# A change to a kernel

A Trainium2 kernel in raw Bass. Each change is traced through the code before it is run; then its result is given, and at the end why.

## The inputs

From the reference program:

~~~python
kernel_name = 'mk_gnn_resnorm_d1_gnn_r32_53ad30'
_drawn_inputs = setup_inputs
def setup_inputs(seed: int=0):
    np.random.seed(seed)
    _w = jnp.asarray
    def _rec_inputs():
        import jax
        import jax.numpy as jnp
        _gk = jax.random.key(seed)
        x = -0.0005121 + 1.001 * jax.random.normal(jax.random.fold_in(_gk, 1), (3125, 64), jnp.float32)
        _s = jax.random.randint(jax.random.fold_in(_gk, 2), (25000,), 0, 3125, jnp.int32)
        _d = jax.random.randint(jax.random.fold_in(_gk, 3), (25000,), 0, 3125, jnp.int32)
        _loop = jnp.arange(3125, dtype=jnp.int32)
        src = jnp.concatenate([_s, _d, _loop])
        dst = jnp.concatenate([_d, _s, _loop])
        _o = jnp.argsort(dst, stable=True)
        src = src[_o]
        dst = dst[_o]
        edge_weight1 = 0.000614103 + 0.999867 * jax.random.normal(jax.random.fold_in(_gk, 12), (53125, 1), jnp.float32)
        return (x, src, dst, edge_weight1)
    x, src, dst, edge_weight1 = _rec_inputs()
    def _L0_gnn_setup():
        import jax, jax.numpy as jnp
        import numpy as np
        N_NODES = 50000
        N_EDGES = 25000
        IN_C, HID_C, OUT_C = (64, 128, 64)
        def _mp_layer(x, src, dst, edge_attr, W, b):
            n = x.shape[0]
            loops = jnp.arange(n, dtype=src.dtype)
            src2 = jnp.concatenate([src, loops])
            dst2 = jnp.concatenate([dst, loops])
            ea2 = jnp.concatenate([edge_attr, jnp.zeros((n, edge_attr.shape[1]), dtype=edge_attr.dtype)], axis=0)
            x_i = x[dst2]
            x_j = x[src2]
            msg = jnp.concatenate([x_i, x_j, ea2], axis=1) @ W + b
            agg = jax.ops.segment_sum(msg, dst2, num_segments=n)
            return jax.nn.relu(agg)
        key = jax.random.key(seed)
        k = jax.random.split(key, 8)
        x = jax.random.normal(k[0], (N_NODES, IN_C), dtype=jnp.float32)
        edge_index = jax.random.randint(k[1], (2, N_EDGES), 0, N_NODES, dtype=jnp.int64)
        edge_attr = jax.random.normal(k[2], (N_EDGES, 1), dtype=jnp.float32)
        s1 = 1.0 / np.sqrt(2 * IN_C + 1)
        s2 = 1.0 / np.sqrt(2 * HID_C + 1)
        W1 = jax.random.uniform(k[3], (2 * IN_C + 1, HID_C), jnp.float32, -s1, s1)
        b1 = jax.random.uniform(k[4], (HID_C,), jnp.float32, -s1, s1)
        W2 = jax.random.uniform(k[5], (2 * HID_C + 1, OUT_C), jnp.float32, -s2, s2)
        b2 = jax.random.uniform(k[6], (OUT_C,), jnp.float32, -s2, s2)
        return {'x': x, 'edge_index': edge_index, 'edge_attr': edge_attr, 'W1': W1, 'b1': b1, 'W2': W2, 'b2': b2}
    _L0_gnn_all = _L0_gnn_setup()
    _L0_gnn_in = {k: v for k, v in _L0_gnn_all.items() if k in ('W1', 'b1', 'W2', 'b2')}
    del _L0_gnn_all
    return {'x': x, 'src': src, 'dst': dst, 'edge_weight1': edge_weight1, 'L0_gnn_W1': _L0_gnn_in['W1'], 'L0_gnn_b1': _L0_gnn_in['b1'], 'L0_gnn_W2': _L0_gnn_in['W2'], 'L0_gnn_b2': _L0_gnn_in['b2']}
def setup_inputs(seed=0):
    import zlib
    import numpy as np
    out = dict(_drawn_inputs(seed))
    spreads = {}
    factors = {}
    for name, (base, spread) in spreads.items():
        noise = np.random.default_rng([zlib.crc32(name.encode()), seed]).standard_normal(out[name].shape)
        drawn = base * np.exp(spread * noise) if base else spread * noise
        out[name] = jnp.asarray(drawn.astype(out[name].dtype))
    for name, factor in factors.items():
        out[name] = (out[name] * factor).astype(out[name].dtype)
    return out
~~~

## The kernel

This version passes the check below. Parts that the changes do not touch are left out, as marked.

~~~python
import concourse.bass as bass
from concourse import mybir
from contextlib import ExitStack
FP32 = mybir.dt.float32
BF16 = mybir.dt.bfloat16
I32 = mybir.dt.int32
FP16 = mybir.dt.float16
ALU = mybir.AluOpType
ACT = mybir.ActivationFunctionType
AX = mybir.AxisListType
N = 3125
C = 64
HID = 128
Q = 125
G = N // Q
EPS = 1e-5
SLOTS = 128
LOOPS = 5
WD = 5
K = N // WD
J = K // Q
PW = 3 * C
XC = C + 1
XW = 3 * XC
WINDOWS = G * G
SET = 8
NSETS = -(-WINDOWS // SET)
EP = 3
EPILOGUES = tuple((a, min(a + EP, G)) for a in range(0, G, EP))
LEAD = 4
KEY_BLOCK = {1: 7, 2: 22, 3: 38, 4: 48}
SUM_SET = {0: 10, 1: 17, 2: 29, 3: 45, 4: 54}
TURN = (18, 25, 32, 41, 50, 60, 69, 78, 82)
def set_size(k):
    return min(SET, WINDOWS - k * SET)
def last_set(g):
    return (g * G + G - 1) // SET
def turn_block(i):
    return TURN[i]
def last_set_block(g):
    return (g * G + G - 1) // SET
XA = 12
KB = 12
VROWS = EP * KB
VFROM = 128 - VROWS
VHALF = 64
ROUND = 12582912.0
LIFT = 64.0
CODE = 128.0
MID = N // 2
BATCHES = ((0, 6), (6, 12), (12, 16), (16, 19), (19, 22), (22, 25))
def gnn(nc, x, x_tiles, dst, edges, edge_attr, W1, b1, W2, b2, out, E):
    EC = E // Q
    BG = max(b - a for a, b in BATCHES)
    with ExitStack() as ctx:
        def sb(name, shape, dt):
            return ctx.enter_context(nc.sbuf_tensor(name, shape, dt))
        def pb(name, shape, dt):
            return ctx.enter_context(nc.psum_tensor(name, shape, dt))
        def sem(name):
            return ctx.enter_context(nc.semaphore(name))
        se_dram = nc.dram_tensor("se_scratch", [N], FP32, kind="Internal").ap()
# ... lines 63 to 68 left out
        iota2 = sb("iota2", [128, SLOTS, 2], BF16)
        thr_neg = sb("thr_neg", [Q, J], FP32)
        x_nat = sb("x_nat", [Q, G, C], FP32)
        base = sb("base", [Q, G, C], FP32)
        se = sb("se", [Q, G], FP32)
        se_rest = sb("se_rest", [Q, G, 2], FP32)
        stats_flat = sb("stats", [Q, VFROM + G * KB], BF16)
        stats = stats_flat[:, VFROM:VFROM + G * KB].rearrange("p (g k) -> p g k", g=G)
        adj = sb("adj", [128, G * G * Q + 1], BF16)
        adj4 = adj[:, 0:G * G * Q].rearrange("p (g h e) -> p g h e", g=G, h=G)
        still = adj[:, 4 * G * Q:4 * G * Q + 512]
        assert 4 * G >= (LEAD + 3) * SET
        free = [G * G * Q]
        def tail(shape, dt):
            n = 1
            for s in shape[1:]:
                n *= s
            n *= 2 if dt in (FP32, I32) else 1
            free[0] -= n + n % 2
            ap = adj[0:shape[0], free[0] - free[0] % 2:free[0] - free[0] % 2 + n]
            free[0] -= free[0] % 2
            if dt is not BF16:
                ap = ap.bitcast(dt)
            if len(shape) == 3:
                ap = ap.rearrange("p (a b) -> p a b", a=shape[1])
            return ap
        se_w = tail([Q, J, WD], FP32)
        se_junk = tail([Q, J * WD, SLOTS], BF16)
        attrs = tail([Q, J, SLOTS], FP32)
        d_f = tail([Q, J, SLOTS], FP32)
        off_idx = tail([Q, J], I32)
        sums_group = free[0] // (G * Q)
        pairs = tail([Q, J, 2 * SLOTS], I32)
        q_f = tail([Q, J, SLOTS], FP32)
        lo_f = tail([Q, J, SLOTS], FP32)
        hi_f = tail([Q, J, SLOTS], FP32)
        m_f = tail([Q, J, SLOTS], FP32)
        key_f = tail([Q, J, SLOTS], FP32)
        assert free[0] // (G * Q) > 5 * (J - 2) + 2
        x_rest = tail([Q, G, C], FP32)
        dst_rows = tail([Q, EC + 2], I32)
        rows16 = tail([Q, EC + 1], FP16)
        edge_of = tail([Q, J, 2], FP32)
        block_of = tail([Q, J], FP32)
        row16 = tail([Q, J, EC + 1], FP16)
        iota5 = tail([Q, Q], FP16)
        thr_mid = tail([Q, J], FP32)
        past = tail([Q, J, Q], FP16)
        pick = tail([Q, J, Q], FP16)
        brows = tail([128, HID], FP32)
        brest = tail([128, 2, HID], FP32)
        bpart = tail([128, 3, HID], BF16)
        junk = tail([Q, J, EC], BF16)
        cnt2 = tail([Q, J], FP32)
        assert free[0] // (G * Q) > 5 and sums_group > 5 * (J - 1) + 2
        keys = sb("keys", [128, WINDOWS, 2], BF16)
        keyl, keyr = keys[:, :, 0], keys[:, :, 1]
        oh = [sb(f"oh{s}", [128, SET, Q, 2], BF16) for s in range(3)]
        x3_flat = sb("x3", [Q, G * XW + 1], BF16)
        x3 = x3_flat[:, 0:G * XW].rearrange("p (g c) -> p g c", g=G)
        z3 = sb("z3", [Q, G, PW], BF16)
        u = [sb(f"u{s}", [Q, EP, 2 * C + 1], FP32) for s in range(2)]
        vt = sb("vt", [128, Q], BF16)
        turn = sb("turn", [128, EP * Q], FP32)
        turn_last = oh[1][:, :, :, :].rearrange("p a b c -> p (a b c)").bitcast(FP32)
        def flat(i):
            return turn_last if i == len(EPILOGUES) - 1 else turn[:, :]
        used = [0]
        def late(shape):
            n = 2
            for d in shape[1:]:
                n *= d
            ap = x3_flat[:, used[0]:used[0] + n].bitcast(FP32)
            used[0] += n
            if len(shape) == 3:
                ap = ap.rearrange("p (a b) -> p a b", a=shape[1])
            return ap
# ... lines 146 to 162 left out
        acc = [pb(f"acc{s}", [128, 512], FP32) for s in range(2)]
        epb = pb("epb", [128, 2, 512], FP32)
        def z_cols(n):
            return epb[0:Q, 0, 0:n * 2 * C].rearrange("p (m c) -> p m c", c=2 * C)
        def bank2(g):
            s = g % 6
            return pset[s // 2][:, s % 2, 0:PW] if s < 4 else acc[5 - s][:, 0:PW]
        MW = C + 2
        BANK_GROUPS = 512 // MW
        NBANK = -(-G // BANK_GROUPS)
        gz_dram = nc.dram_tensor("gz_scratch", [N, C], FP32, kind="Internal").ap()
# ... lines 174 to 176 left out
        free[0] = G * G * Q
# ... lines 178 to 215 left out
        xnat_in = [sem("xnat_in0"), sem("xnat_in1")]
# ... lines 217 to 231 left out
        dist_ready = sem("dist_ready")
        keyt_done = sem("keyt_done")
# ... lines 234 to 241 left out
        sech = sem("se_chain")
        se_parts = sem("se_parts")
        se_ready = sem("se_ready")
        dch = sem("dve_chain")
        oh_ready = sem("oh_ready")
        built = sem("built")
        evac = sem("evac")
        loops_ready = sem("loops_ready")
        zeros_ready = sem("zeros_ready")
        hi_ready = sem("hi_ready")
        rest_ready = sem("rest_ready")
        mid_ready = sem("mid_ready")
        acc_done = sem("acc_done")
        acc_read = sem("acc_read")
        u_ready = sem("u_ready")
        t_ready = sem("t_ready")
        ut_ready = sem("ut_ready")
        h_ready = sem("h_ready")
        ht_ready = sem("ht_ready")
        zp_ready = sem("zp_ready")
        z3_ready = sem("z3_ready")
# ... lines 263 to 269 left out
        def _(gp):
# ... lines 271 to 290 left out
            gp.iota(pairs[:, :, 2 * (SLOTS - LOOPS):2 * SLOTS].rearrange("p j (e t) -> p j e t", t=2),
                    [[Q * WD, J], [1, WD], [0, 2]], base=0, channel_multiplier=WD).then_inc(loops_ready, 1)
            gp.memset(vt[:, :], 0.0).then_inc(zeros_ready, 1)
            gp.memset(bw[:, :, :], 0.0).then_inc(zeros_ready, 1)
            gp.memset(stats_flat[:, 0:VFROM], 0.0).then_inc(zeros_ready, 1)
            gp.memset(x3[:, :, C:XC], 1.0).then_inc(consts, 1)
            gp.memset(x3[:, :, XC + C:2 * XC], 0.0).then_inc(consts, 1)
            gp.memset(x3[:, :, 2 * XC + C:3 * XC], 0.0).then_inc(consts, 1)
            def gather_edges(j):
                gp.wait_ge(off_ready, j + 1)
                gp.indirect_dma_start(pairs[:, j, 0:2 * (SLOTS - LOOPS)], None, edges,
                                      bass.IndirectOffsetOnAxis(off_idx[:, j:j + 1], 0)).then_inc(pairs_in[j], 16)
            def gather_attrs(j):
                gp.indirect_dma_start(attrs[:, j, 0:SLOTS - LOOPS], None, edge_attr,
                                      bass.IndirectOffsetOnAxis(off_idx[:, j:j + 1], 0)).then_inc(attrs_in[j], 16)
# ... lines 306 to 313 left out
            def split_sums(j):
# ... lines 315 to 318 left out
                gp.wait_ge(se_in[j], 16)
                gp.tensor_copy(s0, v.unsqueeze(2).broadcast_to(wide)).then_inc(sech, 1)
                gp.wait_ge(sech, 4 * j + 1)
                gp.tensor_tensor(r[:, :, 0], v, s0[:, :, 0], ALU.subtract).then_inc(sech, 1)
                gp.wait_ge(sech, 4 * j + 2)
                gp.tensor_copy(s1, r[:, :, 0:1].broadcast_to(wide)).then_inc(sech, 1)
                gp.wait_ge(sech, 4 * j + 3)
                gp.tensor_tensor(r[:, :, 1], r[:, :, 0], s1[:, :, 0], ALU.subtract).then_inc(sech, 1)
                gp.wait_ge(sech, 4 * j + 4)
                gp.tensor_copy(s2, r[:, :, 1:2].broadcast_to(wide)).then_inc(se_parts, 1)
            for j in range(J):
                split_sums(j)
            gp.wait_ge(flag_ready, 1)
            missed = gp.value_load(flag[0:1, 0:1], min_val=0, max_val=1)
            with gp.If(missed):
                gp.wait_ge(o_out[0], 16 * ((len(BATCHES) + 1) // 2))
                gp.wait_ge(o_out[1], 16 * (len(BATCHES) // 2))
                gp.memset(g_free[:, 0:1], 0.0).then_inc(g_sems["base_ready"], 1)
                gp.memset(g_free[:, 1:2], 0.0).then_inc(g_sems["z_stored"], 16)
# ... lines 338 to 358 left out
        def _(dve):
            chain = [0]
            def link(ins):
                chain[0] += 1
                ins.then_inc(dch, 1)
                dve.wait_ge(dch, chain[0])
            dve.memset(still, 0.0).then_inc(still_ready, 1)
            dve.wait_ge(dst_in, 16)
            dve.wait_ge(pick_consts, 2)
            dve.tensor_tensor(edge_of, dst_rows[:, 0:2].unsqueeze(1).broadcast_to([Q, J, 2]),
                              block_of.unsqueeze(2).broadcast_to([Q, J, 2]), ALU.subtract).then_inc(pickch, 1)
            dve.wait_ge(pickch, 1)
            def pick_row(j):
                dve.tensor_scalar(past[:, j, :], iota5, edge_of[:, j, 1:2], None, ALU.is_gt).then_inc(pickch, 1)
                dve.wait_ge(pickch, j + 2)
                dve.scalar_tensor_tensor(out=pick[:, j, :], in0=iota5, scalar=edge_of[:, j, 0:1],
                                         in1=past[:, j, :], op0=ALU.is_gt, op1=ALU.subtract).then_inc(pick_ready, 1)
            def row_bank(j):
                return pset[j // 2][0:Q, j % 2, :] if j < 4 else epb[0:Q, 0, :]
            def offset(j):
                if j == 0:
                    dve.wait_ge(rows_done, 1)
                    row = row_bank(0)
                else:
                    dve.wait_ge(rows_copied, j)
                    row = row16[:, j, :]
                link(dve.tensor_scalar(junk[:, j, :], row[:, 0:EC], thr_mid[:, j:j + 1], None, ALU.is_lt, ALU.add,
                                       accum_out=cnt2[:, j:j + 1]))
                dve.scalar_tensor_tensor(out=off_idx[:, j:j + 1], in0=row[:, EC:EC + 1], scalar=float(EC),
                                         in1=cnt2[:, j:j + 1], op0=ALU.mult, op1=ALU.add).then_inc(off_ready, 1)
            pick_row(0)
            pick_row(1)
# ... lines 391 to 396 left out
            def key_distances(j):
                dve.wait_ge(pairs_in[j], 16)
                dve.wait_ge(loops_ready, 2)
                dve.tensor_scalar(d_f[:, j, :], pairs[:, j, 1::2], thr_neg[:, j:j + 1], None, ALU.add)
                link(dve.tensor_scalar(q_f[:, j, :], pairs[:, j, 0::2], -float(Q // 2), 1.0 / Q, ALU.add, ALU.mult))
            def key_tiles(j):
                link(dve.tensor_scalar(hi_f[:, j, :], q_f[:, j, :], ROUND, LIFT - ROUND, ALU.add, ALU.add))
            def key_sums(j):
                link(dve.scalar_tensor_tensor(out=m_f[:, j, :], in0=d_f[:, j, :], scalar=1.0 / WD, in1=hi_f[:, j, :],
                                              op0=ALU.mult, op1=ALU.add))
                dve.tensor_tensor(lo_f[:, j, :], q_f[:, j, :], hi_f[:, j, :], ALU.subtract)
                dve.scalar_tensor_tensor(out=key_f[:, j, :], in0=d_f[:, j, :], scalar=float(WD - 1), in1=m_f[:, j, :],
                                         op0=ALU.is_le, op1=ALU.mult).then_inc(key_ready, 1)
            def attr_sums(j, r0, r1):
                dve.wait_ge(attrs_in[j], 16)
                for r in range(r0, r1):
                    dve.scalar_tensor_tensor(out=se_junk[:, j * WD + r, :], in0=d_f[:, j, :], scalar=float(r),
                                             in1=attrs[:, j, :], op0=ALU.is_equal, op1=ALU.mult,
                                             accum_out=se_w[:, j, r:r + 1]).then_inc(se_ready, 1)
            def onehots(k):
                n = set_size(k)
                if k >= 3:
                    dve.wait_ge(built, k - 2)
                dve.tensor_tensor(
                    out=oh[k % 3][:, 0:n, :, :],
                    in0=iota2[:, 0:Q, :].unsqueeze(1).broadcast_to([128, n, Q, 2]),
                    in1=keys[:, k * SET:k * SET + n, :].unsqueeze(2).broadcast_to([128, n, Q, 2]),
                    op=ALU.is_equal).then_inc(oh_ready, 1)
            def rest_of_x(i, a, b):
                dve.wait_ge(xs_ready, i + 1)
                dve.tensor_tensor(x_rest[:, a:b, :], x_nat[:, a:b, :], x3[:, a:b, 0:C], ALU.subtract).then_inc(xs_rest, 1)
            def low_of_x(i, a, b):
                dve.wait_ge(xm_ready, i + 1)
                dve.tensor_tensor(x3[:, a:b, 2 * XC:2 * XC + C], x_rest[:, a:b, :], x3[:, a:b, XC:XC + C], ALU.subtract)\
                   .then_inc(xl_ready, 1)
            def bias_rest(k):
                before = brows[VHALF:128, :] if k == 0 else brest[VHALF:128, k - 1, :]
                dve.wait_ge(bp_ready, k + 1)
                dve.tensor_tensor(brest[VHALF:128, k, :], before, bpart[VHALF:128, k, :], ALU.subtract).then_inc(br_ready, 1)
            def reduce_sums(g):
                i, m = divmod(g, EP)
                dve.wait_ge(acc_done, g + 1)
                if i >= 2 and m == 0:
                    dve.wait_ge(t_ready, i - 1)
                dve.tensor_reduce(u[i % 2][:, m, C:2 * C + 1], acc[g % 2][0:Q, 0:XW].rearrange("p (t c) -> p c t", t=3), AX.X, ALU.add)\
                   .then_inc(acc_read, 1)
            def z_rest(i):
                a, b = EPILOGUES[i]
                n = b - a
                dve.wait_ge(hi_ready, i + 1)
                dve.tensor_tensor(u[i % 2][:, 0:n, 0:C], z_cols(n)[:, :, 0:C], z3[:, a:b, 0:C], ALU.subtract)\
                   .then_inc(rest_ready, 1)
            def z_low(i):
                a, b = EPILOGUES[i]
                dve.wait_ge(mid_ready, i + 1)
                dve.tensor_tensor(z3[:, a:b, 2 * C:3 * C], u[i % 2][:, 0:b - a, 0:C], z3[:, a:b, C:2 * C], ALU.subtract)\
                   .then_inc(z3_ready, 1)
            rest_of_x(0, 0, XA)
            key_distances(0)
# ... lines 456 to 468 left out
            for k in range(5, NSETS):
# ... lines 470 to 477 left out
                for j in range(1, J):
                    if k == KEY_BLOCK[j] + 2:
                        dve.wait_ge(dist_ready, j)
                        key_tiles(j)
                    if k == KEY_BLOCK[j] + 3:
# ... lines 483 to 485 left out
                        attr_sums(j, k - SUM_SET[j], k - SUM_SET[j] + 1)
                for g in range(G):
                    if k == last_set_block(g) + 6:
                        reduce_sums(g)
                for i in range(len(EPILOGUES)):
                    if k == turn_block(i) + 9:
                        z_rest(i)
                    if k == turn_block(i) + 14:
                        z_low(i)
            last = len(EPILOGUES) - 1
            reduce_sums(G - 2)
            z_low(last - 2)
            fc = [0]
            def fpost(ins):
                fc[0] += 1
                ins.then_inc(fch, 1)
            def flink(ins):
                fpost(ins)
                dve.wait_ge(fch, fc[0])
            def base_of(a, b):
                def over(t):
                    return t.unsqueeze(2).broadcast_to([Q, b - a, C])
                def along(k):
                    return b2w2[:, k:k + 1, :].broadcast_to([Q, b - a, C])
                late_part = f_t[:, 0:b - a, :]
                dve.tensor_tensor(base[:, a:b, :], base[:, a:b, :], along(0), ALU.add)
                flink(dve.tensor_tensor(late_part, over(se[:, a:b]), along(1), ALU.mult))
                flink(dve.tensor_tensor(base[:, a:b, :], base[:, a:b, :], over(stats[:, a:b, 0]), ALU.mult))
                flink(dve.tensor_tensor(base[:, a:b, :], base[:, a:b, :], late_part, ALU.add))
            reduce_sums(G - 1)
            dve.wait_ge(b2_in, 16 * 2)
            for j in range(J):
                dve.wait_ge(se_in[j], 16)
            base_of(0, BATCHES[1][1])
            base_of(BATCHES[1][1], BATCHES[2][1])
            z_rest(last - 1)
            z_low(last - 1)
            z_rest(last)
            z_low(last)
            dve.tensor_reduce(deg_sum[:, :], stats[:, :, 0], AX.X, ALU.add).then_inc(deg_ready, 1)
            na = 0
            for i, (a, b) in enumerate(BATCHES):
# ... lines 528 to 579 left out
            with dve.If(missed):
                dve.wait_ge(o_out[0], 16 * ((len(BATCHES) + 1) // 2))
                dve.wait_ge(o_out[1], 16 * (len(BATCHES) // 2))
                chain = [0]
                def link(ins):
                    chain[0] += 1
                    ins.then_inc(g_sems["fin"], 1)
                    dve.wait_ge(g_sems["fin"], chain[0])
                dve.wait_ge(g_sems["consts"], 3)
                dve.wait_ge(g_sems["loaded"], 16 * 6)
                for layer in range(2):
# ... lines 591 to 603 left out
                    if layer == 0:
                        with dve.Fori(0, G) as g:
                            dve.wait_ge(g_sems["base_ready"], g + 1)
                            dve.tensor_scalar(g_v[:, 0:1], g_sum[:, bass.ds(g, 1), C + 1], 1.0, None, ALU.add)\
                               .then_inc(g_sems["u_ready"], 1)
                            dve.tensor_copy(g_v[:, 1:2], g_sum[:, bass.ds(g, 1), C])
                            dve.tensor_tensor(g_u[:, C:2 * C].unsqueeze(1), g_sum[:, bass.ds(g, 1), 0:C],
                                              x_nat[:, bass.ds(g, 1), :], ALU.add)
                            dve.wait_ge(g_sems["u_ready"], 2 * g + 1)
                            dve.tensor_scalar(g_u[:, 0:C].unsqueeze(1), x_nat[:, bass.ds(g, 1), :], g_v[:, 0:1], None, ALU.mult)\
                               .then_inc(g_sems["u_ready"], 1)
                            dve.wait_ge(g_sems["zs_ready"], g + 1)
                            dve.scalar_tensor_tensor(out=g_t1, in0=epb[0:Q, 0, C:2 * C], scalar=g_v[:, 0:1],
                                                     in1=g_zs[:, 0:C], op0=ALU.mult, op1=ALU.add).then_inc(g_sems["t1_ready"], 1)
                dve.wait_ge(g_sems["base_ready"], G + 1)
                bc = lambda t: t[:, :].unsqueeze(2).broadcast_to([Q, G, C])
# ... lines 620 to 637 left out
        def _(act):
            act.preload_act_table_set("natural_log_exp_and_others")
            act.wait_ge(dst_in, 16)
            act.activation(rows16[:, 0:EC], dst_rows[:, 2:EC + 2], ACT.Copy, bias=-float(MID)).then_inc(rowsf_ready, 1)
            def copy_row(j):
                act.wait_ge(rows_done, j + 1)
                row = pset[j // 2][0:Q, j % 2, :] if j < 4 else epb[0:Q, 0, :]
                act.activation(row16[:, j, :], row[:, 0:EC + 1], ACT.Copy).then_inc(rows_copied, 1)
            copy_row(1)
            copy_row(2)
            def cast_bias(k):
                if k == 0:
                    act.wait_ge(b_in, 16 * 2 * EP)
                else:
                    act.wait_ge(br_ready, k)
                act.activation(bpart[VHALF:128, k, :], brows[VHALF:128, :] if k == 0 else brest[VHALF:128, k - 1, :], ACT.Copy).then_inc(bp_ready, 1)
            def cast_x(i, a, b):
                act.wait_ge(xnat_in[i], 16)
                act.activation(x3[:, a:b, 0:C], x_nat[:, a:b, :], ACT.Copy).then_inc(xs_ready, 1)
            def cast_middle_x(i, a, b):
                act.wait_ge(xs_rest, i + 1)
                act.activation(x3[:, a:b, XC:XC + C], x_rest[:, a:b, :], ACT.Copy).then_inc(xm_ready, 1)
            cast_x(0, 0, XA)
            for j in range(3, J):
# ... lines 662 to 664 left out
            def copy_keys(bank, j):
                act.wait_ge(keyt_done, j + 1)
                act.activation(keyl[:, j * Q:(j + 1) * Q], bank[:, 0:Q], ACT.Copy, scale=float(Q),
                               bias=float(Q // 2) + Q * LIFT + CODE)
                act.activation(keyr[:, j * Q:(j + 1) * Q], bank[:, Q:2 * Q], ACT.Copy, scale=float(WD),
                               bias=CODE - WD * LIFT).then_inc(keys_ready, 1)
            copy_keys(acc[0][:, 0:2 * Q], 0)
            cast_bias(1)
            def distances(j):
                act.wait_ge(pairs_in[j], 16)
                act.wait_ge(loops_ready, 2)
                act.wait_ge(pick_consts, 4)
                act.activation(d_f[:, j, :], pairs[:, j, 1::2], ACT.Identity, bias=thr_neg[:, j:j + 1])
                act.activation(q_f[:, j, :], pairs[:, j, 0::2], ACT.Copy, scale=1.0 / Q, bias=-float(Q // 2) / Q)\
                   .then_inc(dist_ready, 1)
            def evacuate(k):
                w, end = k * SET, k * SET + set_size(k)
                if w <= sums_group * G < end:
                    for j in range(J):
                        act.wait_ge(se_out[j], 16)
                if w <= 6 * G < end:
                    act.wait_ge(bw_in, 16 * 3 * EP)
                act.wait_ge(built, k + 1)
                rows = pset[k % 2][0:Q, :, :].rearrange("p b (w c) -> p (b w) c", c=128)
                while w < end:
                    g, i = divmod(w, G)
                    n = min(end - w, G - i)
                    ins = act.activation(adj4[0:Q, g, :, i * WD:(i + n) * WD].rearrange("p h (w e) -> p h w e", e=WD),
                                         rows[:, w - k * SET:w - k * SET + n, 0:WD * G].rearrange("p w (h e) -> p h w e", h=G),
                                         ACT.Copy)
                    w += n
                ins.then_inc(evac, 1)
            def scale_x(i):
                a, b = EPILOGUES[i]
                for s in xnat_in:
                    act.wait_ge(s, 16)
                act.wait_ge(acc_read, b)
                if i >= 2:
                    act.wait_ge(z3_ready, i - 1)
                act.activation(stats[:, a:b, 0:3], u[i % 2][:, 0:b - a, 2 * C:2 * C + 1].broadcast_to([Q, b - a, 3]), ACT.Copy)
                for m in range(b - a):
                    ins = act.activation(u[i % 2][:, m, 0:C], x_nat[:, a + m, :], ACT.Copy, scale=u[i % 2][:, m, 2 * C:2 * C + 1])
                ins.then_inc(u_ready, 1)
            def copy_turned(i):
                n = (EPILOGUES[i][1] - EPILOGUES[i][0]) * Q
                act.wait_ge(t_ready, i + 1)
                if i == 0:
                    act.wait_ge(zeros_ready, 2)
                act.activation(flat(i)[:, 0:n], epb[:, 0, 0:n], ACT.Copy)
                act.activation(vt[VHALF:128, :], epb[VHALF:128, 1, 0:Q], ACT.Copy).then_inc(ut_ready, 1)
            def copy_hidden(i):
                n = (EPILOGUES[i][1] - EPILOGUES[i][0]) * Q
                act.wait_ge(h_ready, i + 1)
                act.activation(flat(i)[:, 0:n], epb[:, 0, 0:n], ACT.Relu).then_inc(ht_ready, 1)
            def cast_high(i):
                a, b = EPILOGUES[i]
                act.wait_ge(zp_ready, i + 1)
                act.activation(base[:, a:b, :], z_cols(b - a)[:, :, C:2 * C], ACT.Copy)
                act.activation(z3[:, a:b, 0:C], z_cols(b - a)[:, :, 0:C], ACT.Copy).then_inc(hi_ready, 1)
            def cast_middle(i):
                a, b = EPILOGUES[i]
                act.wait_ge(rest_ready, i + 1)
                act.activation(z3[:, a:b, C:2 * C], u[i % 2][:, 0:b - a, 0:C], ACT.Copy).then_inc(mid_ready, 1)
            evacuate(0)
            cast_x(1, XA, G)
            for k in range(1, LEAD):
                evacuate(k)
            cast_middle_x(1, XA, G)
            for b in range(NSETS):
                if b + LEAD < NSETS:
                    evacuate(b + LEAD)
                if b == 3:
                    cast_bias(2)
                for j in range(1, J):
                    if b == KEY_BLOCK[j] - 5:
                        distances(j)
                for j in range(1, J):
                    if b == KEY_BLOCK[j]:
                        copy_keys(epb[:, 0, 0:2 * Q], j)
                for i in range(len(EPILOGUES)):
                    if b == turn_block(i) - 2:
                        scale_x(i)
                    if b == turn_block(i):
                        copy_turned(i)
                    if b == turn_block(i) + 1:
                        copy_hidden(i)
                    if b == turn_block(i) + 2:
                        cast_high(i)
                    if b == turn_block(i) + 6:
                        cast_middle(i)
            last = len(EPILOGUES) - 1
            scale_x(last)
            copy_hidden(last - 1)
            cast_high(last - 1)
            copy_turned(last)
            cast_middle(last - 1)
            copy_hidden(last)
            cast_high(last)
            cast_middle(last)
            na = 0
            for i, (a, b) in enumerate(BATCHES):
# ... lines 766 to 772 left out
                act.wait_ge(fact, na + 3)
                act.activation(f_y[:, 0:n], f_g[:, 0:n], ACT.Exp, scale=-0.5).then_inc(fact, 1)
                na += 4
            act.wait_ge(flag_ready, 1)
            missed = act.value_load(flag[0:1, 0:1], min_val=0, max_val=1)
            with act.If(missed):
                act.wait_ge(o_out[0], 16 * ((len(BATCHES) + 1) // 2))
                act.wait_ge(o_out[1], 16 * (len(BATCHES) // 2))
                with act.Fori(0, G) as g:
                    act.wait_ge(g_sems["t_ready"], g + 1)
                    act.activation(g_ut, epb[:, 0, 0:Q], ACT.Copy)
                    act.activation(g_vt, epb[0:2, 0, Q:2 * Q], ACT.Copy).then_inc(g_sems["ut_ready"], 1)
                    act.wait_ge(g_sems["h_ready"], g + 1)
                    act.activation(g_ht, epb[:, 0, 256:256 + Q], ACT.Relu).then_inc(g_sems["ht_ready"], 1)
                    act.wait_ge(g_sems["zp_ready"], g + 1)
                    act.wait_ge(g_sems["base_ready"], g + 1)
                    act.wait_ge(g_sems["z_stored"], 16 * (g + 1))
                    act.activation(g_zs, epb[0:Q, 0, 0:3 * C], ACT.Copy).then_inc(g_sems["zs_ready"], 1)
                act.wait_ge(g_sems["fin"], 4)
                act.activation(ge[:, :, :], go[:, :, :], ACT.Exp).then_inc(g_sems["fin_act"], 1)
# ... lines 793 to 796 left out
                act.wait_ge(g_sems["fin"], 11)
                act.activation(gw[:, :], gs[:, :], ACT.Sqrt, scale=1.0 / C, bias=EPS).then_inc(g_sems["fin_act"], 1)
        @block.tensor
        def _(pe):
            def keep_going(n):
                for _ in range(n):
                    pe.matmul(epb[:, 1, :], still[:, 0:128], still, start=True, stop=True)
# ... lines 804 to 812 left out
            def turn_keys(bank, j):
                pe.wait_ge(key_ready, j + 1)
                pe.transpose(bank[:, 0:Q], lo_f[:, j, :], ident[0:Q, 0:Q])
                pe.transpose(bank[:, Q:2 * Q], key_f[:, j, :], ident[0:Q, 0:Q]).then_inc(keyt_done, 1)
            keep_going(9)
            turn_keys(acc[0], 0)
            keep_going(4)
            def build(k):
                if k >= 2:
                    pe.wait_ge(evac, k - 1)
                pe.wait_ge(oh_ready, k + 1)
                for i in range(set_size(k)):
                    ins = pe.matmul(pset[k % 2][0:Q, i // 4, i % 4 * 128:i % 4 * 128 + WD * G],
                                    oh[k % 3][:, i, :, 0], oh[k % 3][:, i, :, 1], start=True, stop=True)
                ins.then_inc(built, 1)
            def layer1(g, h0, h1):
                if h0 == 0:
                    pe.wait_ge(evac, last_set(g) + 1)
                    if g == 0:
                        pe.wait_ge(xm_ready, 1)
                        pe.wait_ge(xl_ready, 1)
                        pe.wait_ge(keys_ready, 1)
                    if g >= 2:
                        pe.wait_ge(acc_read, g - 1)
                for h in range(h0, h1):
                    if g == 0 and h == XA:
                        pe.wait_ge(xm_ready, 2)
                        pe.wait_ge(xl_ready, 2)
                    ins = pe.matmul(acc[g % 2][0:Q, 0:XW], adj4[0:Q, g, h, :], x3[:, h, :],
                                    start=(h == 0), stop=(h == G - 1))
                if h1 == G:
                    ins.then_inc(acc_done, 1)
            def turn_sums(i):
                a, b = EPILOGUES[i]
                pe.wait_ge(u_ready, i + 1)
                pe.wait_ge(se_parts, (b - 1) // 5 + 1)
                pe.wait_ge(rest_ready, i)
                if i == 0:
                    pe.wait_ge(zeros_ready, 3)
                keys_before = [j for j in range(1, J) if KEY_BLOCK[j] <= turn_block(i)]
                if keys_before:
                    pe.wait_ge(keys_ready, keys_before[-1] + 1)
                for m in range(b - a):
                    pe.transpose(epb[:, 0, m * Q:(m + 1) * Q], u[i % 2][:, m, 0:2 * C], ident[0:Q, 0:Q])
                pe.matmul(epb[:, 1, 0:Q], stats_flat[:, VFROM + b * KB - 128:VFROM + b * KB], ident16[0:Q, :], start=True, stop=True)\
                  .then_inc(t_ready, 1)
            def hidden(i):
                groups = EPILOGUES[i][1] - EPILOGUES[i][0]
                n = groups * Q
                if i == 0:
                    pe.wait_ge(w_in, 16 * 3)
                    pe.wait_ge(bw_in, 16 * 3 * EP)
                pe.wait_ge(ut_ready, i + 1)
                pe.matmul(epb[:, 0, 0:n], w1c[:, :], flat(i)[:, 0:n], start=True, stop=False)
                for m in range(groups):
                    ins = pe.matmul(epb[:, 0, m * Q:(m + 1) * Q], bw[:, EP - groups + m, :], vt[:, :],
                                    start=False, stop=(m == groups - 1))
                ins.then_inc(h_ready, 1)
            def messages(i):
                a, b = EPILOGUES[i]
                pe.wait_ge(ht_ready, i + 1)
                for m in range(b - a):
                    ins = pe.matmul(z_cols(b - a)[:, m, :], flat(i)[:, m * Q:(m + 1) * Q], w2c[:, :], start=True, stop=True)
                ins.then_inc(zp_ready, 1)
            def layer2(g, h0, h1):
                for h in range(h0, h1):
                    ins = pe.matmul(bank2(g)[0:Q, :], adj4[0:Q, g, h, :], z3[:, h, :],
                                    start=(h == 0), stop=(h == G - 1))
                if h1 == G:
                    ins.then_inc(acc2_done, 1)
            for k in range(LEAD):
                build(k)
                if k >= 1:
                    keep_going(1)
            for b in range(NSETS):
                if 0 < b < NSETS - LEAD:
# ... lines 889 to 897 left out
                for j in range(1, J):
                    if b == KEY_BLOCK[j]:
                        pe.wait_ge(rest_ready, len([i for i in range(len(EPILOGUES)) if turn_block(i) + 2 < b]))
                        turn_keys(epb[:, 0, :], j)
                for i in range(len(EPILOGUES)):
# ... lines 903 to 909 left out
            known = EPILOGUES[last - 1][0]
            pe.wait_ge(z3_ready, last - 1)
            layer2(0, 0, known)
            hidden(last - 1)
# ... lines 914 to 918 left out
            hidden(last)
            pe.wait_ge(acc_read, G)
            layer2(4, 0, known)
            messages(last)
            layer2(5, 0, known)
            pe.wait_ge(z3_ready, last + 1)
            for g in range(6):
                layer2(g, known, G)
            for g in range(6, G):
                pe.wait_ge(acc2_read, g - 5)
                layer2(g, 0, G)
                if g == BATCHES[0][1]:
                    pe.wait_ge(deg_ready, 1)
                    pe.wait_ge(rest_ready, last + 1)
                    pe.matmul(epb[0:1, 0, 0:1], deg_sum[:, :], ones_f[:, :], start=True, stop=True).then_inc(degs_ready, 1)
            pe.wait_ge(flag_ready, 1)
            missed = pe.value_load(flag[0:1, 0:1], min_val=0, max_val=1)
            with pe.If(missed):
                pe.wait_ge(o_out[0], 16 * ((len(BATCHES) + 1) // 2))
                pe.wait_ge(o_out[1], 16 * (len(BATCHES) // 2))
                pe.wait_ge(g_sems["consts"], 3)
                pe.wait_ge(g_sems["loaded"], 16 * 6)
                for layer in range(2):
# ... lines 942 to 958 left out
                    if layer == 0:
                        with pe.Fori(0, G) as g:
                            pe.wait_ge(g_sems["u_ready"], 2 * g + 2)
                            pe.transpose(epb[:, 0, 0:Q], g_u, ident[0:Q, 0:Q])
                            pe.transpose(epb[0:2, 0, Q:2 * Q], g_v[:, :], ident[0:Q, 0:Q]).then_inc(g_sems["t_ready"], 1)
                            pe.wait_ge(g_sems["ut_ready"], g + 1)
                            pe.matmul(epb[:, 0, 256:256 + Q], w1c[:, :], g_ut, start=True, stop=False)
                            pe.matmul(epb[:, 0, 256:256 + Q], g_bw1, g_vt, start=False, stop=True).then_inc(g_sems["h_ready"], 1)
                            pe.wait_ge(g_sems["ht_ready"], g + 1)
# ... lines 968 to 970 left out
        def _(sp):
            sp.dma_start(dst_rows, dst).then_inc(dst_in, 16)
            sp.wait_ge(dst_in, 16)
            sp.dma_start(x_nat[:, 0:XA, :], x_tiles[:, 0:XA, :]).then_inc(xnat_in[0], 16)
            sp.dma_start(w1c[:, :], W1[0:2 * C, :]).then_inc(w_in, 16)
            sp.dma_start(w2c[:, 0:C], W2[HID:2 * HID, :]).then_inc(w_in, 16)
            sp.dma_start(w2c[:, C:2 * C], W2[0:HID, :]).then_inc(w_in, 16)
            row_b1 = b1.rearrange("(a n) -> a n", a=1)
            row_w1 = W1[2 * C:2 * C + 1, :]
            sp.dma_start(brows[VHALF:VFROM + 3, :], row_b1.broadcast_to([VFROM + 3 - VHALF, HID])).then_inc(b_in, 16)
            sp.dma_start(brows[VFROM + 3:VFROM + KB, :], row_w1.broadcast_to([KB - 3, HID])).then_inc(b_in, 16)
            for m in range(1, EP):
                at_m = VFROM + m * KB
                sp.dma_start(brows[at_m:at_m + 3, :], row_b1.broadcast_to([3, HID])).then_inc(b_in, 16)
                sp.dma_start(brows[at_m + 3:at_m + KB, :], row_w1.broadcast_to([KB - 3, HID])).then_inc(b_in, 16)
            sp.wait_ge(pairs_in[0], 16)
# ... lines 987 to 1026 left out
def kernel(x, src, dst, edge_weight1, L0_gnn_W1, L0_gnn_b1, L0_gnn_W2, L0_gnn_b2):
# ... lines 1028 to 1032 left out
    E = src.shape[0]
# ... lines 1034 to 1041 left out
    for name, a in (("x", x), ("x_tiles", x_tiles), ("dst", dst_rows), ("edges", edges), ("edge_attr", attr), ("W1", L0_gnn_W1), ("b1", L0_gnn_b1),
# ... lines 1043 to 1045 left out
        args.append(nc.dram_tensor(f"in_{name}", a.shape, _mybir.dt.from_np(a.dtype), kind="ExternalInput").ap())
    out = nc.dram_tensor("out_0", [N, C], _mybir.dt.float32, kind="ExternalOutput").ap()
# ... lines 1048 to 1051 left out
~~~

## The check

Each version is built for the chip and then run in the instruction-level simulator with its race detector on. The run must end, and the outputs must be finite and agree with the reference within bounds. A version can fail by a data race, a semaphore race, a deadlock, NaN or inf, wrong values, a read of memory that it has not written, or a refusal by the build. The simulator fills memory that was never written with NaN and refuses most reads of bytes that still belong to an earlier tile.

## Change 1, to the kernel above

~~~diff
--- before.py
+++ after.py
@@ -28,8 +28,8 @@
 EP = 3
 EPILOGUES = tuple((a, min(a + EP, G)) for a in range(0, G, EP))
 LEAD = 4
-KEY_BLOCK = {1: 7, 2: 22, 3: 38, 4: 48}
-SUM_SET = {0: 10, 1: 17, 2: 29, 3: 45, 4: 54}
+KEY_BLOCK = {1: 7, 2: 22, 3: 34, 4: 42}
+SUM_SET = {0: 10, 1: 17, 2: 29, 3: 36, 4: 41}
 TURN = (18, 25, 32, 41, 50, 60, 69, 78, 82)
 def set_size(k):
     return min(SET, WINDOWS - k * SET)
@@ -37,6 +37,10 @@
     return (g * G + G - 1) // SET
 def turn_block(i):
     return TURN[i]
+BAND = 8
+BANDS = tuple((a, min(a + BAND, G)) for a in range(0, G, BAND))
+def scale_block(i):
+    return max(last_set_block(EPILOGUES[i][1] - 1) + 7, TURN[i - 2] + 14 if i >= 2 else 0)
 def last_set_block(g):
     return (g * G + G - 1) // SET
 XA = 12
@@ -75,9 +79,9 @@
         stats_flat = sb("stats", [Q, VFROM + G * KB], BF16)
         stats = stats_flat[:, VFROM:VFROM + G * KB].rearrange("p (g k) -> p g k", g=G)
         adj = sb("adj", [128, G * G * Q + 1], BF16)
-        adj4 = adj[:, 0:G * G * Q].rearrange("p (g h e) -> p g h e", g=G, h=G)
-        still = adj[:, 4 * G * Q:4 * G * Q + 512]
-        assert 4 * G >= (LEAD + 3) * SET
+        bands = [adj[:, a * G * Q:b * G * Q].rearrange("p (h e) -> p h e", h=G) for a, b in BANDS]
+        assert BAND * G % SET == 0
+        still = adj[:, BAND * G * Q:BAND * G * Q + 512]
         free = [G * G * Q]
         def tail(shape, dt):
             n = 1
@@ -97,14 +101,12 @@
         attrs = tail([Q, J, SLOTS], FP32)
         d_f = tail([Q, J, SLOTS], FP32)
         off_idx = tail([Q, J], I32)
-        sums_group = free[0] // (G * Q)
         pairs = tail([Q, J, 2 * SLOTS], I32)
         q_f = tail([Q, J, SLOTS], FP32)
         lo_f = tail([Q, J, SLOTS], FP32)
         hi_f = tail([Q, J, SLOTS], FP32)
         m_f = tail([Q, J, SLOTS], FP32)
         key_f = tail([Q, J, SLOTS], FP32)
-        assert free[0] // (G * Q) > 5 * (J - 2) + 2
         x_rest = tail([Q, G, C], FP32)
         dst_rows = tail([Q, EC + 2], I32)
         rows16 = tail([Q, EC + 1], FP16)
@@ -120,7 +122,8 @@
         bpart = tail([128, 3, HID], BF16)
         junk = tail([Q, J, EC], BF16)
         cnt2 = tail([Q, J], FP32)
-        assert free[0] // (G * Q) > 5 and sums_group > 5 * (J - 1) + 2
+        scratch_band = free[0] // (G * Q) // BAND
+        assert scratch_band * BAND * G > (max(KEY_BLOCK[J - 1] + 4, SUM_SET[J - 1] + WD)) * SET
         keys = sb("keys", [128, WINDOWS, 2], BF16)
         keyl, keyr = keys[:, :, 0], keys[:, :, 1]
         oh = [sb(f"oh{s}", [128, SET, Q, 2], BF16) for s in range(3)]
@@ -248,6 +251,7 @@
         evac = sem("evac")
         loops_ready = sem("loops_ready")
         zeros_ready = sem("zeros_ready")
+        degrees_ready = sem("degrees_ready")
         hi_ready = sem("hi_ready")
         rest_ready = sem("rest_ready")
         mid_ready = sem("mid_ready")
@@ -440,6 +444,17 @@
                     dve.wait_ge(t_ready, i - 1)
                 dve.tensor_reduce(u[i % 2][:, m, C:2 * C + 1], acc[g % 2][0:Q, 0:XW].rearrange("p (t c) -> p c t", t=3), AX.X, ALU.add)\
                    .then_inc(acc_read, 1)
+            def scale_x(i):
+                a, b = EPILOGUES[i]
+                n = b - a
+                if i == 0:
+                    for s in xnat_in:
+                        dve.wait_ge(s, 16)
+                if i >= 2:
+                    dve.wait_ge(z3_ready, i - 1)
+                dve.wait_ge(acc_read, b)
+                dve.tensor_tensor(u[i % 2][:, 0:n, 0:C], x_nat[:, a:b, :],
+                                  u[i % 2][:, 0:n, 2 * C:2 * C + 1].broadcast_to([Q, n, C]), ALU.mult).then_inc(u_ready, 1)
             def z_rest(i):
                 a, b = EPILOGUES[i]
                 n = b - a
@@ -492,9 +507,13 @@
                         z_rest(i)
                     if k == turn_block(i) + 14:
                         z_low(i)
+                for i in range(len(EPILOGUES)):
+                    if k == scale_block(i):
+                        scale_x(i)
             last = len(EPILOGUES) - 1
             reduce_sums(G - 2)
             z_low(last - 2)
+            scale_x(last - 1)
             fc = [0]
             def fpost(ins):
                 fc[0] += 1
@@ -513,6 +532,7 @@
                 flink(dve.tensor_tensor(base[:, a:b, :], base[:, a:b, :], over(stats[:, a:b, 0]), ALU.mult))
                 flink(dve.tensor_tensor(base[:, a:b, :], base[:, a:b, :], late_part, ALU.add))
             reduce_sums(G - 1)
+            scale_x(last)
             dve.wait_ge(b2_in, 16 * 2)
             for j in range(J):
                 dve.wait_ge(se_in[j], 16)
@@ -679,32 +699,23 @@
                    .then_inc(dist_ready, 1)
             def evacuate(k):
                 w, end = k * SET, k * SET + set_size(k)
-                if w <= sums_group * G < end:
+                if w == scratch_band * BAND * G:
                     for j in range(J):
                         act.wait_ge(se_out[j], 16)
-                if w <= 6 * G < end:
                     act.wait_ge(bw_in, 16 * 3 * EP)
                 act.wait_ge(built, k + 1)
+                n = end - w
                 rows = pset[k % 2][0:Q, :, :].rearrange("p b (w c) -> p (b w) c", c=128)
-                while w < end:
-                    g, i = divmod(w, G)
-                    n = min(end - w, G - i)
-                    ins = act.activation(adj4[0:Q, g, :, i * WD:(i + n) * WD].rearrange("p h (w e) -> p h w e", e=WD),
-                                         rows[:, w - k * SET:w - k * SET + n, 0:WD * G].rearrange("p w (h e) -> p h w e", h=G),
-                                         ACT.Copy)
-                    w += n
+                c = w // (BAND * G)
+                at_w = (w - c * BAND * G) * WD
+                ins = act.activation(bands[c][0:Q, :, at_w:at_w + n * WD].rearrange("p h (w e) -> p h w e", e=WD),
+                                     rows[:, 0:n, 0:WD * G].rearrange("p w (h e) -> p h w e", h=G), ACT.Copy)
                 ins.then_inc(evac, 1)
-            def scale_x(i):
+            def copy_degrees(i):
                 a, b = EPILOGUES[i]
-                for s in xnat_in:
-                    act.wait_ge(s, 16)
                 act.wait_ge(acc_read, b)
-                if i >= 2:
-                    act.wait_ge(z3_ready, i - 1)
-                act.activation(stats[:, a:b, 0:3], u[i % 2][:, 0:b - a, 2 * C:2 * C + 1].broadcast_to([Q, b - a, 3]), ACT.Copy)
-                for m in range(b - a):
-                    ins = act.activation(u[i % 2][:, m, 0:C], x_nat[:, a + m, :], ACT.Copy, scale=u[i % 2][:, m, 2 * C:2 * C + 1])
-                ins.then_inc(u_ready, 1)
+                act.activation(stats[:, a:b, 0:3], u[i % 2][:, 0:b - a, 2 * C:2 * C + 1].broadcast_to([Q, b - a, 3]), ACT.Copy)\
+                   .then_inc(degrees_ready, 1)
             def copy_turned(i):
                 n = (EPILOGUES[i][1] - EPILOGUES[i][0]) * Q
                 act.wait_ge(t_ready, i + 1)
@@ -743,7 +754,7 @@
                         copy_keys(epb[:, 0, 0:2 * Q], j)
                 for i in range(len(EPILOGUES)):
                     if b == turn_block(i) - 2:
-                        scale_x(i)
+                        copy_degrees(i)
                     if b == turn_block(i):
                         copy_turned(i)
                     if b == turn_block(i) + 1:
@@ -753,7 +764,7 @@
                     if b == turn_block(i) + 6:
                         cast_middle(i)
             last = len(EPILOGUES) - 1
-            scale_x(last)
+            copy_degrees(last)
             copy_hidden(last - 1)
             cast_high(last - 1)
             copy_turned(last)
@@ -825,6 +836,8 @@
                     ins = pe.matmul(pset[k % 2][0:Q, i // 4, i % 4 * 128:i % 4 * 128 + WD * G],
                                     oh[k % 3][:, i, :, 0], oh[k % 3][:, i, :, 1], start=True, stop=True)
                 ins.then_inc(built, 1)
+            def block_of_adj(g, h):
+                return bands[g // BAND][0:Q, h, g % BAND * Q:(g % BAND + 1) * Q]
             def layer1(g, h0, h1):
                 if h0 == 0:
                     pe.wait_ge(evac, last_set(g) + 1)
@@ -838,13 +851,14 @@
                     if g == 0 and h == XA:
                         pe.wait_ge(xm_ready, 2)
                         pe.wait_ge(xl_ready, 2)
-                    ins = pe.matmul(acc[g % 2][0:Q, 0:XW], adj4[0:Q, g, h, :], x3[:, h, :],
+                    ins = pe.matmul(acc[g % 2][0:Q, 0:XW], block_of_adj(g, h), x3[:, h, :],
                                     start=(h == 0), stop=(h == G - 1))
                 if h1 == G:
                     ins.then_inc(acc_done, 1)
             def turn_sums(i):
                 a, b = EPILOGUES[i]
                 pe.wait_ge(u_ready, i + 1)
+                pe.wait_ge(degrees_ready, i + 1)
                 pe.wait_ge(se_parts, (b - 1) // 5 + 1)
                 pe.wait_ge(rest_ready, i)
                 if i == 0:
@@ -876,7 +890,7 @@
                 ins.then_inc(zp_ready, 1)
             def layer2(g, h0, h1):
                 for h in range(h0, h1):
-                    ins = pe.matmul(bank2(g)[0:Q, :], adj4[0:Q, g, h, :], z3[:, h, :],
+                    ins = pe.matmul(bank2(g)[0:Q, :], block_of_adj(g, h), z3[:, h, :],
                                     start=(h == 0), stop=(h == G - 1))
                 if h1 == G:
                     ins.then_inc(acc2_done, 1)
~~~

### Trace

1. The diff, hunk by hunk.
   - `KEY_BLOCK` 3: 38→34, 4: 48→42. `SUM_SET` 3: 45→36, 4: 54→41. These move key transposes (`epb` bank 0), `copy_keys`, `distances` and `attr_sums`.
   - `BAND`, `BANDS` and `scale_block` are new.
   - `adj4` becomes `bands` (8 groups per band, h outermost). `still` moves to column 25000.
   - `sums_group` and its asserts go; `scratch_band` and a new assert come.
   - New semaphore `degrees_ready`.
   - `scale_x` moves from the Scalar to the Vector engine (`u`, `x_nat`, `u_ready`), with calls in the loop and in the tail.
   - `evacuate` writes one band per set; its DMA waits move to the first set of `scratch_band`.
   - `copy_degrees` keeps only the `stats` copy.
   - `block_of_adj` feeds `layer1` and `layer2`; `turn_sums` adds a wait on `degrees_ready`.

2. Band layout. Do writer and readers agree? N=3125, G=25, Q=125, WINDOWS=625, NSETS=79. `BAND * G % SET` is 200 % 8 = 0, so no set straddles a band.
   - Set 0: c=0, `at_w`=0, 40 columns per h.
   - Set 50: w=400, c=2, `at_w`=0.
   - Set 78: w=624, n=1, c=3, `at_w`=24·5=120, columns 120 to 125 of a 125-wide band.

   Window g·25+i lands at local column (g%8)·125+5i, which is what `g % BAND * Q` reads. The output pattern [125, 25, n, 5] has the same rank as before. The layout agrees.

3. Scratch. A set now writes across every h of its band, so is scratch hit early? E=53125 gives EC=425. The tail takes, in 2-byte units: `se_w` 50, `se_junk` 3200, `attrs` and `d_f` 2560, `off_idx` 10, `pairs` 2560, five key buffers 6400, `x_rest` 3200, `dst_rows` 854, `rows16` 426, `edge_of` and `block_of` 30, `row16` 2130, `iota5` 126, `thr_mid` 10, `past` and `pick` 1252, bias buffers 1152, `junk` 2126, `cnt2` 10. That is about 26096, so `free[0]` is about 52029. Divided by 3125 this is 16, and `scratch_band` = 2, which begins at 50000 and set 50. The assert compares 400 with max(46, 46)·8 = 368 and holds. Bands 0 and 1 end at 50000, below all scratch.

4. Are scratch readers finished at set 50? `evacuate(50)` waits `built` 51, which follows `onehots(50)`. The printed key stages and attribute sums finish by Vector iteration 45 or 46, and the key transposes sit at PE block 42. The DMA readers are covered by `se_out[j]` and `bw_in`, taken when w == 400. This closes on `if w == scratch_band * BAND * G`.

5. `still` at 25000 is in band 1, first written by set 25, against set 12 before (window 100 of group 4). The printed `keep_going` calls are in the prologue, so this place is safer than the old one.

6. `scale_x` on the Vector engine. It reads column 2C of `u` after `dve.wait_ge(acc_read, b)`, the increment of its own `reduce_sums`, so the same-engine read is semaphore-ordered. Its operands are SBUF tensors. For i ≥ 2, `z3_ready` i−1 covers the earlier `z_low` reading that `u` slot. `scale_block(2)` = max(28+7, 32) = 35, and `scale_block(3)` = max(37+7, 39) = 44. PE block 41 waits on Vector iteration 44, which needs `built` 42, made by then. `u_ready` and `degrees_ready` are both waited in `turn_sums`, so the transposes and the `stats` matmul have their producers. No fault here.

7. `KEY_BLOCK` against `TURN` = (18, 25, 32, 41, ...). Both use `epb` bank 0. Does the new block 34 fall inside epilogue 2? The Scalar queue gives the order: `copy_turned(2)` at b=32, `copy_hidden(2)` at b=33, `copy_keys(epb[:, 0, 0:2 * Q], 3)` at b=34, then `cast_high(2)` later in b=34. The old blocks 38 and 48 fell after the last TURN+2 (34 and 43), so the guard waited for that epilogue's `z_rest`.

8. The guard now: `pe.wait_ge(rest_ready, len([... if turn_block(i) + 2 < b]))`. For b=34: 18+2 and 25+2 count, but 32+2 < 34 is false, so the wait is `rest_ready` ≥ 2. Epilogue 2 is not covered. `turn_keys(3)` otherwise waits only on `key_ready` 4, a Vector increment. It writes `epb[:, 0, 0:250]`.

9. The PE placement of `turn_sums`, `hidden` and `messages` is in lines left out. Can any placement save it? `copy_keys(3)` follows `copy_hidden(2)` on the Scalar queue, so `hidden(2)` must not depend on the keys having been copied. Suppose `hidden(2)` precedes `turn_keys(3)`: the transposes overwrite columns 0 to 250, which `copy_hidden(2)` reads over 0 to 375, and neither wait in step 8 is set by that read. Suppose `turn_keys(3)` came first on the PE: `hidden(2)` waits only on `ut_ready` 3, set before `copy_keys(3)`, and would overwrite the keys. Either way a read and a write lack an edge.

10. The evacuation chain: does it supply the edge? `build(k)` waits `evac` k−1. A build of set 38 around block 34 waits 37, whose last increment is `evacuate(36)`, in Scalar iteration 32. `copy_hidden(2)` is in iteration 33, after `evacuate(37)`, so it is not ordered. Next, `messages(2)` waits only `ht_ready` 3, which precedes `copy_keys(3)`. So `messages(2)` may write z columns over keys that the Scalar engine is still reading.

11. Block 42 and epilogue 3 (TURN 41). The Scalar order is `copy_turned(3)` at 41, `copy_keys(4)` then `copy_hidden(3)` at 42. The guard counts 18, 25, 32, since 41+2 < 42 is false: `rest_ready` ≥ 3. `turn_keys(4)` can overwrite the turned sums that `copy_turned(3)` reads. `hidden(3)` waits `ut_ready` 4, already set by `copy_turned(3)`, so it can overwrite the keys before `copy_keys(4)` finishes. `turn_sums` carries the `keys_ready` wait, but only for keys with `KEY_BLOCK[j] <= turn_block(i)`; 42 <= 41 is false, and `hidden` and `messages` have no such wait.

12. Is the bank conflict real on the chip? The Trainium skill's PSUM page says a TensorE write and a ScalarE read of one bank and quadrant at once is a collision that the hardware neither stalls nor arbitrates, so only a semaphore could order these, and none does.

13. Weighing. The banded layout, scratch waits and moved `scale_x` hold. The moved key blocks put two transposes in the middle of epilogues 2 and 3 on the same bank, with no wait for the Scalar reads on either side; the missing edge is there on every schedule. Wrong values could follow from overwritten keys, but the unordered PSUM accesses around block 34 are met first. The forecast is a data race on `epb` bank 0 between the tensor engine and the Scalar engine.

Verdict before the run: it fails with a data race (chance of passing: 4 in 100).

### Result

The version failed with a data race.

~~~text
PsumBankConflict: PSUM bank conflict (core 0): Activation READ(epb) and the earlier PE WRITE(epb) both use PSUM bank 6, partitions 0-31, and nothing orders them: the earlier instruction is PE instruction #661 and engine Activation is only synchronized with PE instructions through #643.
Prior Instruction I-2375 :  PE Matmult out=[dt.float32@epb_set+125:[[1024, 128], [1, 125]]] in=[dt.float32@ident_set:[[128, 125], [1, 125]], dt.float32@adj_set+32056:[[39063, 125], [1, 128]]] start_tensor_calc=True stop_tensor_calc=True is_transpose=True tile_size=(128, 128) tile_position=(0, 0)  update:S[keyt_done]++1
Current Instruction I-1303 : ACT Activation wait:S[h_ready]>=3 out=[dt.float32@turn_set:[[375, 128], [1, 375]]] in=[dt.float32@epb_set:[[1024, 128], [1, 375]], 0, 1, 0] func=ActivationFunctionType.Relu  update:S[ht_ready]++1
~~~

## Trying a fix

Step 9 found it: PE #661, incrementing `keyt_done`, is `turn_keys(3)`; the Activation waiting `h_ready` ≥ 3 is `copy_hidden(2)`, synchronized only through #643. `KEY_BLOCK` must miss every epilogue: 34 and 42 become 36 and 40; `SUM_SET` must follow their `dist_ready` waits.

~~~diff
--- before.py
+++ after.py
@@ -29,6 +29,6 @@
 EPILOGUES = tuple((a, min(a + EP, G)) for a in range(0, G, EP))
 LEAD = 4
-KEY_BLOCK = {1: 7, 2: 22, 3: 34, 4: 42}
-SUM_SET = {0: 10, 1: 17, 2: 29, 3: 36, 4: 41}
+KEY_BLOCK = {1: 7, 2: 22, 3: 36, 4: 40}
+SUM_SET = {0: 10, 1: 17, 2: 29, 3: 39, 4: 44}
 TURN = (18, 25, 32, 41, 50, 60, 69, 78, 82)
 def set_size(k):
~~~

At 36 and 40 the guard asks `rest_ready` 3, and `turn_sums(3)` asks `keys_ready` 5. Between the two transposes, `build(44)`'s likely place gives `evac` 43, after `copy_keys(3)`. `key_tiles` runs at 38 and 42, before sums at 39 and 44, which do not overlap. The scratch assert compares 400 with 392. The risk is a deadlock if left-out layer work runs later than supposed, or a hidden fault in the bands; passing is more likely. Chance of passing: 80 in 100.

The patched version passed the check.

The run confirms that the conflict is gone; the patched version was not run on a chip. The patch cures the fault: at 36 the guard asks for `rest_ready` 3. It gives up part of the earlier placing, 36 for 34, with sums ending at 48, not 45. The `SUM_SET` move was not tested alone. That `build(44)` puts `copy_keys(3)` before the second key transpose rests on left-out lines; a `keys_ready` wait before `turn_keys` could state it.

## Why change 1 failed

The deciding rule is from the message and the PSUM page of the Trainium skill: two engines on one bank and quadrant need an order between them. Before the change, 38 and 48 made the guard ask for `rest_ready` 3 and 4; `z_rest` follows `cast_high`, which follows `copy_hidden` on the Scalar queue. A chip would likely be harmed (not run): the transposes can overwrite 250 of the 375 columns.

The trace in hindsight. The forecast was right. Steps 8 and 9 decided it and hold; the left-out lines had hidden which of step 9's two orders the PE takes. Step 11's second conflict, at block 42, did not show in a run; the patched version moves that transpose to 40, before epilogue 3.

The trace missed one likely race: `attr_sums(4)` moved to iteration 41 reads `d_f`, while the printed `dist_ready` wait for it sits at iteration 44. Step 4 asked when the sums end, not whether they start after their producer. The patched version has the wait at 42 and the sums from 44. Lines around that call are left out and no run reported it, so this is not settled. Step 6 also rests on the left-out place of `turn_sums`.

To carry over. When a block index that shares a PSUM bank with another stage is moved, re-evaluate each guard that counts by comparing indices at the new value, and check that the wait it yields covers the stage now holding the bank. Check too that each consumer moved earlier still follows the wait for its producer.
